# A change to a kernel

A Trainium2 kernel in Tile. Each change is traced through the code before it is run; then its result is given, and at the end why.

## The inputs

The reference program's inputs, by name, type and shape:

~~~text
x: float32 [2708, 512]
adj: int32 [2708, 2708]
L0_gnn_weight: float32 [512, 512]
L1_gnn_W_nb: float32 [512, 512]
L1_gnn_b_nb: float32 [512]
L1_gnn_W_line: float32 [512, 512]
L1_gnn_b_line: float32 [512]
L2_gnn_W: float32 [8, 512, 64]
L2_gnn_a1: float32 [8, 64]
L2_gnn_a2: float32 [8, 64]
L3_gnn_W_self: float32 [512, 512]
L3_gnn_b_self: float32 [512]
L3_gnn_W_nb: float32 [512, 512]
L3_gnn_b_nb: float32 [512]
L3_gnn_W_comb: float32 [1024, 512]
L3_gnn_b_comb: float32 [512]
~~~

## The kernel

This version passes the check below. Parts that the changes do not touch are left out, as marked.

~~~python
from contextlib import ExitStack
import concourse.bass as bass
import concourse.tile as tile
from concourse import bass_isa, mybir
from concourse.masks import make_identity
from concourse._compat import with_exitstack
F32 = mybir.dt.float32
F32R = mybir.dt.float32r
BF16 = mybir.dt.bfloat16
I32 = mybir.dt.int32
I8 = mybir.dt.int8
I16 = mybir.dt.int16
AF = mybir.ActivationFunctionType
ALU = mybir.AluOpType
AX = mybir.AxisListType
PSUM = bass.MemoryType.PSUM
DRAM = bass.MemoryType.DRAM
# ... lines 18 to 23 stand in the diff
SLOPE2 = 0.2
ABSENT, PRESENT, FIRST = -127.0, 1.0, 2.0
CLAMP = 1.0
F_MAX = 30.0
W_MAX = 1.0e10
TINY = 1.0e-30
@with_exitstack
def fast_layers(
    ctx: ExitStack,
    tc: tile.TileContext,
    x_in: bass.AP,
    adj: bass.AP,
    w0: bass.AP,
    w_nb1T: bass.AP,
    b_nb1: bass.AP,
    w_line1T: bass.AP,
    b_line1: bass.AP,
    w2: bass.AP,
    a1: bass.AP,
    a2: bass.AP,
    w_self: bass.AP,
    b_self: bass.AP,
    w_nb3: bass.AP,
# ... lines 47 to 51 left out
):
    nc = tc.nc
    N, D = x_in.shape
    H, _, O = w2.shape
    NC = -(-N // R)
    NF = D // P
    O1 = O + 1
    last_rows = N - (NC - 1) * R
    assert last_rows <= TAIL and TAIL + last_rows <= R
    def rows(c):
        return min(R, N - c * R)
    def move(engine, dst, src):
        if dst.shape[0] == last_rows:
            cut = last_rows // 16 * 16
            engine.dma_start(dst[:cut], src[:cut])
            engine.dma_start(dst[cut:], src[cut:])
        else:
            engine.dma_start(dst, src)
    sizes = [4, 4, 4, 4, 3, 3]
    assert sum(sizes) == NC
    groups = [list(range(sum(sizes[:g]), sum(sizes[: g + 1]))) for g in range(len(sizes))]
    KMAX = max(sizes)
    WG = KMAX * R
# ... lines 75 to 85 stand in the diff
    nc.gpsimd.memset(ident1, 1.0)
    nc.vector.tensor_copy(ident1[:, :R], ident[:, :R])
    ones = const.tile([P, 1], F32, name="ones")
    nc.gpsimd.memset(ones, 1.0)
    eps = const.tile([P, 1], F32, name="eps")
    nc.gpsimd.memset(eps, EPS)
    deg = const.tile([P, NC], F32, name="deg")
    nc.gpsimd.memset(deg, 1.0)
    ind = const.tile([P, NC], F32, name="ind")
    nc.gpsimd.memset(ind, 0.0)
    signs = const.tile([P, NC, len(groups)], F32, name="signs")
    nc.gpsimd.memset(signs, 0.0)
    limit = const.tile([P, 1], F32, name="limit")
    nc.gpsimd.memset(limit, NEIGHBORS - 0.5)
    f12 = const.tile([P, NC, 2 * H], F32, name="f12")
    nc.gpsimd.memset(f12, 0.0)
    index = const.tile([P, NC], F32, name="index")
    nc.gpsimd.iota(
        index, pattern=[[R, NC]], base=0, channel_multiplier=1, allow_small_or_imprecise_dtypes=True
    )
    nc.gpsimd.iota(
        index[TAIL:, NC - 1 :],
        pattern=[[0, 1]],
        base=(NC - 1) * R,
# ... lines 110 to 112 left out
    def load_weight(pool, src, name, tag=None, k=NF):
        w = pool.tile([P, k, src.shape[1]], F32, name=name, tag=tag or name)
        for i in range(k):
            nc.sync.dma_start(w[:, i], src[i * P : (i + 1) * P, :])
        return w
    def load_row(pool, src, name, tag=None):
        t = pool.tile([P, D], F32, name=name, tag=tag or name)
        nc.sync.dma_start(t, bass.AP(tensor=src.tensor, offset=src.offset, ap=[[0, P], [1, D]]))
# ... lines 121 to 124 left out
    def norm(xc, n):
# ... lines 126 to 129 left out
        rs = small.tile([P, 1], F32, name="ln_rs")
# ... lines 131 to 137 left out
    def relu_T(hn, n):
        pt = ps.tile([P, NF, R], F32, name="hT_ps", tag="ps")
# ... lines 140 to 144 left out
    def staged(count, *stages):
        for step in range(count + max(lag for lag, _ in stages)):
            for lag, fn in stages:
                if 0 <= step - lag < count:
                    fn(step - lag)
    def dense(src, product_of, twice=True, more=()):
        kept = {}
        def size(c):
            return R if twice else rows(c)
        def load(c):
            kept[c] = load_x(src, c, twice=twice)
        def normalize(c):
            kept[c] = kept[c], norm(kept[c], size(c))
        def transpose(c):
            kept[c] = kept[c][0], relu_T(kept[c][1], size(c))
        def multiply(c):
            product_of(c, *kept.pop(c), size(c))
        return (0, load), (1, normalize), (2, transpose), (3, multiply), *more
# ... lines 163 to 176 left out
    def load_x(src, c, name="x", pool=None, bufs=6, twice=False):
        n = rows(c)
        t = (pool or common).tile([P, D], F32, name=name, bufs=bufs)
        if twice and c == NC - 1:
            nc.gpsimd.memset(t[:R], 0.0)
            move(nc.sync, t[TAIL : TAIL + n, :], src[c * R : c * R + n, :])
        move(nc.sync, t[:n], src[c * R : c * R + n, :])
        return t
    bias3 = dram.tile([1, D], F32, name="bias3")
    fused = [dram.tile([D, D], F32, name=f"fused{i}") for i in range(2)]
    with tc.tile_pool(name="pre", bufs=2) as pre:
        ws = [load_weight(pre, w_self, "ws")]
# ... lines 189 to 196 left out
        for i in range(2):
            wsT = pre.tile([P, NF, D], F32, name="wsT")
            for f in range(NF):
                pt = ps.tile([P, NF, P], F32, name="wsT_ps", tag="ps")
                for k in range(NF):
                    nc.tensor.transpose(pt[:, k, :], ws[i][:, f, k * P : (k + 1) * P], ident)
                nc.scalar.copy(wsT[:, :, f * P : (f + 1) * P], pt)
            wf = pre.tile([P, NF, D], F32, name="wf")
            for f in range(NF):
                po = ps.tile([P, D], F32, name="fused_ps", tag="ps")
                for k in range(NF):
                    nc.tensor.matmul(
                        po,
                        wsT[:, k, f * P : (f + 1) * P],
                        wc[:, i * NF + k, :],
                        start=(k == 0),
                        stop=(k == NF - 1),
                    )
                nc.vector.tensor_copy(wf[:, f, :], po)
            nc.gpsimd.dma_start(fused[i].rearrange("(k p) o -> p k o", p=P), wf)
        part = pre.tile([P, D], F32, name="part", bufs=1)
        nc.vector.tensor_scalar(part, wc[:, 0, :], bcol[:, 0:1], None, op0=ALU.mult)
        for k in range(1, 2 * NF):
            nc.vector.scalar_tensor_tensor(
                part, wc[:, k, :], bcol[:, k : k + 1], part, op0=ALU.mult, op1=ALU.add
            )
        pb = ps.tile([P, D], F32, name="bias3_ps", tag="ps")
# ... lines 224 to 230 stand in the diff
        g, k = where[m]
        v = vT[g][:n, k, cs[0] * R : (cs[-1] + 1) * R]
        return v.rearrange("p (c r) -> p c r", r=R)
    def by_chunk(t, cs):
        return t[:, : len(cs) * R].rearrange("p (c r) -> p c r", r=R)
    def matmuls(acc, parts, weight, k, m):
        q = 2 if m < NC - 1 else 1
        for i in range(q):
            nc.tensor.matmul(
                acc[:R],
                weight[:, k * R : (k + 1) * R],
                parts[:, i, :],
# ... lines 243 to 245 left out
    def aggregate(weight_of, parts, before, after, lead=2):
        units = [(g, m) for g in range(len(groups)) for m in range(NC)]
        weight, loaded, acc = {}, {}, {}
        def make(i):
            g, m = units[i]
            weight[i] = weight_of(m, groups[g])
        def multiply(i):
            g, m = units[i]
            cs = groups[g]
            if m == 0:
                for c in cs:
                    acc[c] = ps.tile([P, D], F32, name="acc", tag="ps")
            for k, c in enumerate(cs):
                matmuls(acc[c], parts[m], weight[i], k, m)
            del weight[i]
            if m == NC // 2:
                loaded.update((c, before(c)) for c in cs)
            if g and m < len(groups[g - 1]):
                c = groups[g - 1][m]
                after(c, acc.pop(c), loaded.pop(c))
        staged(len(units), (0, make), (lead, multiply))
        for c in groups[-1]:
            after(c, acc.pop(c), loaded.pop(c))
    x1 = dram.tile([N, D], F32, name="x1")
    x2 = dram.tile([N, D], F32, name="x2")
    x3 = dram.tile([N, D], F32, name="x3")
# ... lines 272 to 278 stand in the diff
        def product0(c, xc, hT, n):
            po = ps.tile([P, D], F32, name="h0_ps", tag="ps")
            product(po, hT, w0s, n)
            h0[c] = halves(ring, po, c)
        with tc.tile_pool(name="l0", bufs=2) as wk:
            units = [(g, m) for g in range(len(groups)) for m in range(NC)]
            tiles, acc, sums, xs = {}, {}, {}, {}
            def load0(i):
                g, m = units[i]
                if i == 2 * NC:
                    l1_weights.extend(
                        load_weight(weights, w, name, tag="w")
                        for w, name in ((w_nb1T, "wn"), (w_line1T, "wl"))
                    )
                cs, n, gw = groups[g], rows(m), width(groups[g])
                ai = wk.tile([R, WG], I32, name="ai", bufs=4)
                block = adj[m * R : m * R + n, cs[0] * R : cs[0] * R + gw]
                if m == NC - 1:
                    nc.gpsimd.memset(ai[:, :gw], 0)
                    move(nc.sync, ai[TAIL : TAIL + n, :gw], block)
                move(nc.sync, ai[:n, :gw], block)
                tiles[i] = ai
            def count0(i):
# ... lines 302 to 321 left out
                sign = wk.tile([R, WG], BF16, name="sign", bufs=1)
                nc.scalar.activation(
# ... lines 324 to 327 left out
                    scale=-1.0,
# ... lines 329 to 331 left out
            def multiply0(i):
                g, m = units[i]
                cs, n = groups[g], rows(m)
                K = len(cs)
                ar, ab = tiles.pop(i)
                if m == 0:
                    for c in cs:
                        acc[c] = ps.tile([P, D], F32, name="acc", tag="ps")
                    sums[g] = wk.tile([R, KMAX, NC], F32, name="sums")
# ... lines 341 to 345 left out
                pt = ps.tile([P, KMAX, P], F32, name="vT_ps", tag="ps")
# ... lines 347 to 365 left out
                for k, c in enumerate(cs):
                    n = rows(c)
                    xc = xs.pop(c)
                    r = common.tile([P, D], F32, name="y", tag="t", bufs=3)
                    if k % 2:
                        nc.vector.tensor_scalar(
                            r[:n],
                            acc.pop(c)[:n],
# ... lines 374 to 376 left out
                            op1=ALU.mult,
                        )
                    else:
                        nc.scalar.activation(
                            r[:n], acc.pop(c)[:n], AF.Relu, scale=nrm[:n, k : k + 1]
                        )
                    nc.gpsimd.tensor_tensor(xc[:n], xc[:n], r[:n], ALU.add)
                    move(nc.scalar, x1[c * R : c * R + n, :], xc[:n])
            def first_dense(lag, fn):
                return lag, lambda i: fn(i) if i < NC else None
            staged(
                len(units),
                (0, load0),
                *[first_dense(lag, fn) for lag, fn in dense(x_in, product0)],
# ... lines 391 to 397 stand in the diff
        h1 = {}
        g, k = where[NC - 1]
        move(nc.sync, vT[g][TAIL : TAIL + last_rows, k, :], vT[g][:last_rows, k, :])
        rdeg = const.tile([P, NC], F32, name="rdeg")
        nc.vector.tensor_scalar(rdeg, deg, 1.0, None, op0=ALU.max)
        nc.vector.reciprocal(rdeg, rdeg)
        rcnt = const.tile([P, NC], F32, name="rcnt")
        nc.vector.tensor_scalar(rcnt, deg, float(NEIGHBORS), 1.0, op0=ALU.min, op1=ALU.max)
        nc.vector.reciprocal(rcnt, rcnt)
        last = const.tile([P, NC], F32, name="last")
        nc.vector.tensor_reduce(last, signs, AX.X, ALU.add)
        nc.vector.tensor_scalar(last, last, float(N), 0.5, op0=ALU.add, op1=ALU.mult)
        lastr = wk.tile([R, NC * R], I16, name="lastr")
        for k in range(0, NC, KMAX):
            pt = ps.tile([P, KMAX * R], F32, name="last_ps", tag="ps")
            for c in range(k, min(NC, k + KMAX)):
                nc.tensor.transpose(
                    pt[:R, (c - k) * R : (c - k + 1) * R],
                    last[:R, c : c + 1].to_broadcast([R, R]),
                    ident[:R, :R],
                )
            w = (min(NC, k + KMAX) - k) * R
            nc.scalar.copy(lastr[:, k * R : k * R + w], pt[:R, :w])
        def product1(c, xc, hT, size):
# ... lines 422 to 425 left out
            po = ps.tile([P, D], F32, name="line_ps", tag="ps")
# ... lines 427 to 434 left out
        staged(NC, *dense(x1, product1))
        w2s = weights.tile([P, NF, H, O], F32, name="w2s", tag="w")
        for f in range(NF):
            nc.sync.dma_start(w2s[:, f], w2[:, f * P : (f + 1) * P, :].rearrange("h p o -> p h o"))
        def weight1(m, cs):
            kt = wk.tile([R, WG], F32R, name="kt", bufs=3)
            nc.vector.scalar_tensor_tensor(
                by_chunk(kt, cs),
                lastr[:, cs[0] * R : (cs[-1] + 1) * R].rearrange("p (c r) -> p c r", r=R),
                index[:R, m : m + 1],
                pattern(m, cs),
                op0=ALU.is_ge,
                op1=ALU.mult,
            )
            return kt
        def after1(c, acc, xc):
            n = rows(c)
            y = common.tile([P, D], F32, name="y", tag="t", bufs=3)
            nc.vector.scalar_tensor_tensor(
                y[:n], acc[:n], rcnt[:n, c : c + 1], bn[:n], op0=ALU.mult, op1=ALU.add
            )
            nc.vector.scalar_tensor_tensor(
                y[:n], y[:n], SLOPE1, y[:n], op0=ALU.mult, op1=ALU.max
# ... lines 458 to 488 stand in the diff
                nc.vector.tensor_reduce(f[:n, i, :], t[:n], AX.X, ALU.add)
            nc.vector.tensor_scalar(
                f12[:n, c, :],
                f[:n].rearrange("p i h -> p (i h)"),
                F_MAX + 1.0,
                -F_MAX - 1.0,
                op0=ALU.min,
# ... lines 496 to 621 stand in the diff
        )
        h3 = {}
        def product3(c, xc, hT, size):
            n = rows(c)
            pn = ps.tile([P, D], F32, name="nb3_ps", tag="ps")
            product(pn, hT, wn, size)
            h3[c] = halves(ring, pn, c)
            po = ps.tile([P, D], F32, name="self_ps", tag="ps")
            product(po, hT, ws, size)
            y = common.tile([P, D], F32, name="y", tag="t", bufs=3)
# ... lines 632 to 637 stand in the diff
            return kt
        def before3(c):
            return load_x(x3, c), load_x(s3, c, name="sc", pool=wk, bufs=4)
        def after3(c, acc, loaded):
            n = rows(c)
            xc, sc = loaded
            nc.vector.scalar_tensor_tensor(
                sc[:n], acc[:n], rdeg[:n, c : c + 1], sc[:n], op0=ALU.mult, op1=ALU.add
            )
            nc.vector.scalar_tensor_tensor(
                xc[:n], sc[:n], 0.0, xc[:n], op0=ALU.max, op1=ALU.add
            )
            move(nc.scalar, out[c * R : c * R + n, :], xc[:n])
        aggregate(weight3, h3, before3, after3)
@with_exitstack
def general_layers(
    ctx: ExitStack,
    tc: tile.TileContext,
    x_in: bass.AP,
    adj: bass.AP,
    w0: bass.AP,
    w_nb1T: bass.AP,
# ... lines 660 to 672 left out
):
    nc = tc.nc
    N, D = x_in.shape
    H, _, O = w2.shape
    NC = -(-N // P)
    GW = 512
    NF = D // P
    JPG = GW // P
    def rows(c):
        return min(P, N - c * P)
    groups = [
# ... lines 684 to 686 left out
    const = ctx.enter_context(tc.tile_pool(name="const", bufs=1))
    xpool = ctx.enter_context(tc.tile_pool(name="xpool", bufs=1))
    small = ctx.enter_context(tc.tile_pool(name="small", bufs=3))
    ident = const.tile([P, P], F32, name="ident")
# ... lines 691 to 693 left out
    ones = const.tile([P, P], F32, name="ones")
# ... lines 695 to 697 left out
    deg = const.tile([P, NC], F32, name="deg")
# ... lines 699 to 703 left out
    vT = [xpool.tile([P, len(cs), N], I8, name=f"vT{g}") for g, (_, _, cs) in enumerate(groups)]
    def load_weight(pool, src, name, k=NF):
        w = pool.tile([P, k, src.shape[1]], F32, name=name)
        nc.scalar.dma_start(w, src.rearrange("(k p) o -> p k o", p=P))
        return w
    def load_row(pool, src, name):
        t = pool.tile([P, D], F32, name=name)
        nc.scalar.dma_start(t, bass.AP(tensor=src.tensor, offset=src.offset, ap=[[0, P], [1, D]]))
        return t
    def norm_relu(c, dst):
# ... lines 714 to 720 left out
        rs = small.tile([P, 1], F32, name="ln_rs")
# ... lines 722 to 724 left out
    def transpose_rows(pool, psum, src, n, tag):
        pt = psum.tile([P, NF, P], F32, name=f"{tag}_ps", tag="tr")
# ... lines 727 to 731 left out
    def spread(psum, dst, col, cs):
        for k in range(0, len(cs), JPG):
            part = cs[k : k + JPG]
            pt = psum.tile([P, JPG * P], F32, name="spread_ps", tag="tr")
# ... lines 736 to 748 left out
    with tc.tile_pool(name="l0c", bufs=1) as cp, tc.tile_pool(name="l0w", bufs=2) as wk, tc.tile_pool(
        name="l0acc", bufs=1, space=PSUM
    ) as pacc, tc.tile_pool(name="l0ps", bufs=2, space=PSUM) as ps:
        w0s = load_weight(cp, w0, "w0s")
        for g, (g0, gw, cs) in enumerate(groups):
            sup = [pacc.tile([P, GW], F32, name=f"sup{f}") for f in range(NF)]
            part = wk.tile([P, GW], F32, name="part")
            for m in range(NC):
# ... lines 757 to 775 left out
                mask = wk.tile([P, GW], BF16, name="mask")
# ... lines 777 to 794 left out
                pt = ps.tile([P, JPG, P], BF16, name="vt_ps", tag="tr")
# ... lines 796 to 826 left out
                r = wk.tile([P, D], F32, name="r0")
# ... lines 828 to 830 left out
    nc.vector.tensor_scalar(rdeg, deg, 1.0, None, op0=ALU.max)
    nc.vector.reciprocal(rdeg, rdeg)
    empty = const.tile([P, NC], F32, name="empty")
    nc.vector.tensor_scalar(empty, deg, 0.5, None, op0=ALU.is_lt)
    filled = const.tile([P, NC], F32, name="filled")
    nc.vector.tensor_scalar(filled, deg, 0.5, None, op0=ALU.is_gt)
    def aggregate(wk, pacc, g, level, after=None):
        g0, gw, _ = groups[g]
        agg = [pacc.tile([P, GW], F32, name=f"agg{f}") for f in range(NF)]
        for m in range(NC):
            n = rows(m)
            src = vT[m // JPG][:n, m % JPG, g0 : g0 + gw]
            kt = wk.tile([P, GW], F32, name="kt", bufs=3)
            nc.vector.tensor_scalar(kt[:n, :gw], src, level, None, op0=ALU.is_ge)
            if after is not None:
                after(src)
            for f in range(NF):
                nc.tensor.matmul(
                    agg[f][:, :gw],
                    h[:n, m, f * P : (f + 1) * P],
                    kt[:n, :gw],
                    start=(m == 0),
                    stop=(m == NC - 1),
                )
        return agg
    def mean(wk, ps, agg, g, col):
        _, gw, cs = groups[g]
        rb = wk.tile([P, GW], F32, name="rb", bufs=1)
# ... lines 859 to 863 left out
    with tc.tile_pool(name="l1c", bufs=1) as cp, tc.tile_pool(name="l1w", bufs=2) as wk, tc.tile_pool(
        name="l1acc", bufs=1, space=PSUM
    ) as pacc, tc.tile_pool(name="l1ps", bufs=2, space=PSUM) as ps:
        wl = load_weight(cp, w_line1T, "wl")
        wn = load_weight(cp, w_nb1T, "wn")
# ... lines 869 to 871 left out
        nc.vector.tensor_scalar(rcnt, deg, float(NEIGHBORS), 1.0, op0=ALU.min, op1=ALU.max)
# ... lines 873 to 877 left out
        for g, (g0, gw, cs) in enumerate(groups):
# ... lines 879 to 902 left out
    O1 = O + 1
    with tc.tile_pool(name="l2c", bufs=1) as cp:
        wh = cp.tile([P, NC, H, O1], F32, name="wh")
# ... lines 906 to 908 left out
        f2 = cp.tile([P, NC, H], F32, name="f2")
# ... lines 910 to 914 left out
        with tc.tile_pool(name="l2p", bufs=1) as pp, tc.tile_pool(name="l2pw", bufs=2) as wk, tc.tile_pool(
            name="l2pps", bufs=2, space=PSUM
        ) as ps:
            w2s = pp.tile([P, NF, H, O], F32, name="w2s")
# ... lines 919 to 964 left out
        cuts = [round(i * NC / NG2) for i in range(NG2 + 1)]
        WMAX = max(b - a for a, b in zip(cuts, cuts[1:])) * P
        NPC = 2
# ... lines 968 to 970 left out
        with tc.tile_pool(name="l2w", bufs=1) as wk, tc.tile_pool(
            name="l2acc", bufs=2, space=PSUM
        ) as pacc, tc.tile_pool(name="l2ps", bufs=4, space=PSUM) as ps:
            def width(cs):
                return min(N, (cs[-1] + 1) * P) - cs[0] * P
            def pattern(m, c0, w):
                return vT[m // JPG][: rows(m), m % JPG, c0 * P : c0 * P + w]
# ... lines 978 to 1043 left out
            def finish(item, acc):
                c0, cs, hd = item
                w, K = width(cs), len(cs)
                ot = wk.tile([O1, WMAX], F32, name="ot")
                for p, lo, hi in pieces(w):
                    nc.scalar.copy(ot[:, lo:hi], acc[p][:, : hi - lo])
                u = wk.tile([P, K, O1], F32, name="u")
                for k in range(0, K, JPG):
                    part = cs[k : k + JPG]
                    pt = ps.tile([P, JPG, O1], F32, name="out_ps", tag="tr")
                    for j, c in enumerate(part):
                        n = rows(c)
                        nc.tensor.transpose(
                            pt[:n, j, :], ot[:, (k + j) * P : (k + j) * P + n], ident[:O1, :O1]
                        )
                        nc.vector.scalar_tensor_tensor(
                            u[:n, k + j, :],
                            whsum[:n, hd, :],
                            empty[:n, c : c + 1],
                            pt[:n, j, :],
                            op0=ALU.mult,
                            op1=ALU.add,
                        )
                rs = wk.tile([P, K, 1], F32, name="rs")
                y = wk.tile([P, K, O], F32, name="y")
                e = wk.tile([P, K, O], F32, name="e")
                th = wk.tile([P, K, O], F32, name="th")
                for k, q, n in runs(cs):
                    s = slice(k, k + q)
                    xs = x[:n, c0 + k : c0 + k + q, hd * O : (hd + 1) * O]
                    nc.vector.reciprocal(rs[:n, s], u[:n, s, O:O1])
                    nc.vector.tensor_tensor(
                        y[:n, s], u[:n, s, :O], rs[:n, s].to_broadcast([n, q, O]), ALU.mult
                    )
                    nc.vector.tensor_scalar(e[:n, s], y[:n, s], 0.0, None, op0=ALU.min)
                    nc.scalar.activation(th[:n, s], e[:n, s], AF.Tanh, scale=0.5)
                    nc.scalar.activation(e[:n, s], e[:n, s], AF.Exp)
                    nc.vector.scalar_tensor_tensor(
                        e[:n, s], e[:n, s], 1.0, th[:n, s], op0=ALU.add, op1=ALU.mult
                    )
                    nc.vector.scalar_tensor_tensor(
                        e[:n, s], y[:n, s], 0.0, e[:n, s], op0=ALU.max, op1=ALU.add
                    )
                    nc.gpsimd.tensor_tensor(xs, xs, e[:n, s], ALU.add)
# ... lines 1088 to 1112 left out
    with tc.tile_pool(name="l3h", bufs=1) as hp3, tc.tile_pool(name="l3c", bufs=1) as cp, tc.tile_pool(
        name="l3w", bufs=1
    ) as wk, tc.tile_pool(name="l3acc", bufs=1, space=PSUM) as pacc, tc.tile_pool(
# ... lines 1116 to 1118 left out
        ws = load_weight(cp, w_self, "ws")
        wn = load_weight(cp, w_nb3, "wn3")
# ... lines 1121 to 1128 left out
        for g, (g0, gw, cs) in enumerate(groups):
# ... lines 1130 to 1172 left out
    with tc.tile_pool(name="verdict", bufs=1) as pool:
        verdict = pool.tile([1, 1], I32, name="verdict")
# ... lines 1175 to 1184 left out
def kernel(**inputs):
# ... lines 1186 to 1189 left out
    arrays, args = {}, []
    for name in _INS:
# ... lines 1192 to 1194 left out
        args.append(
            nc.dram_tensor(f"in_{name}", a.shape, mybir.dt.from_np(a.dtype), kind="ExternalInput").ap()
        )
    shape = arrays["in_x"].shape
# ... lines 1199 to 1203 left out
~~~

## The check

Each version is built for the chip and then run in the instruction-level simulator with its race detector on. The run must end, and the outputs must be finite and agree with the reference within bounds. A version can fail by a data race, a semaphore race, a deadlock, NaN or inf, wrong values, a read of memory that it has not written, or a refusal by the build. The simulator fills memory that was never written with NaN and refuses most reads of bytes that still belong to an earlier tile. Tile gives a tile its slot at its first write; tiles of one tag take their slots in the order in which the code first writes them, while other ready work may be reordered; a deadlock over slots is found when the kernel is built.

## Change 1, to the kernel above

~~~diff
--- before.py
+++ after.py
@@ -18,6 +18,7 @@
 P = 128
 R = 126
 TAIL = 64
+RING = 14
 EPS = 1e-5
 NEIGHBORS = 64
 SLOPE1 = 0.01
@@ -75,11 +76,16 @@
     def width(cs):
         return min(N, (cs[-1] + 1) * R) - cs[0] * R
     const = ctx.enter_context(tc.tile_pool(name="const", bufs=1))
-    common = ctx.enter_context(tc.tile_pool(name="common", bufs=2))
     small = ctx.enter_context(tc.tile_pool(name="small", bufs=4))
     weights = ctx.enter_context(tc.tile_pool(name="weights", bufs=2))
     dram = ctx.enter_context(tc.tile_pool(name="dram", bufs=1, space=DRAM))
-    ps = ctx.enter_context(tc.tile_pool(name="ps", bufs=8, space=PSUM))
+    def open_front():
+        nonlocal front, common, ps
+        front = ctx.enter_context(ExitStack())
+        common = front.enter_context(tc.tile_pool(name="common", bufs=2, reuse_waits="tile"))
+        ps = front.enter_context(tc.tile_pool(name="ps", bufs=8, space=PSUM, reuse_waits="tile"))
+    front = common = ps = None
+    open_front()
     ident = const.tile([P, P], F32, name="ident")
     make_identity(nc, ident)
     ident1 = const.tile([P, P], BF16, name="ident1")
@@ -224,7 +230,7 @@
         nc.tensor.matmul(pb[:1], ones, part, start=True, stop=True)
         nc.vector.tensor_tensor(bc[:1], pb[:1], bc[:1], ALU.add)
         nc.gpsimd.dma_start(bias3, bc[:1])
-    vpool = ctx.enter_context(tc.tile_pool(name="vpool", bufs=1))
+    vpool = ctx.enter_context(tc.tile_pool(name="vpool", bufs=1, side="right"))
     vT = [vpool.tile([R, len(cs), NC * R], I8, name=f"vT{g}") for g, cs in enumerate(groups)]
     where = {c: (g, k) for g, cs in enumerate(groups) for k, c in enumerate(cs)}
     def pattern(m, cs, n=R):
@@ -272,7 +278,7 @@
     s3 = dram.tile([N, D], F32, name="s3")
     rT = dram.tile([H, NC * R], F32, name="rT")
     with ExitStack() as ring_ctx:
-        ring = ring_ctx.enter_context(tc.tile_pool(name="ring", bufs=NC - 1))
+        ring = ring_ctx.enter_context(tc.tile_pool(name="ring", bufs=NC - 1, side="right"))
         w0s = load_weight(weights, w0, "w0s", tag="w")
         h0 = {}
         l1_weights = []
@@ -391,7 +397,7 @@
                 (3, count0),
                 (4, multiply0),
             )
-        wk = ring_ctx.enter_context(tc.tile_pool(name="l1", bufs=1))
+        wk = ring_ctx.enter_context(tc.tile_pool(name="l1", bufs=1, side="right"))
         bl = load_row(wk, b_line1, "bl")
         bn = load_row(wk, b_nb1, "bn")
         wn, wl = l1_weights
@@ -458,31 +464,74 @@
             )
             nc.gpsimd.tensor_tensor(xc[:n], xc[:n], y[:n], ALU.add)
             move(nc.scalar, x2[c * R : c * R + n, :], xc[:n])
-        aggregate(weight1, h1, lambda c: load_x(x1, c), after1)
-    with tc.tile_pool(name="l2", bufs=1) as cp:
-        l2p = ExitStack()
-        pp = l2p.enter_context(tc.tile_pool(name="l2p", bufs=2))
-        wh = cp.tile([R, NC, H, O1], F32, name="wh")
-        nc.gpsimd.memset(wh[:, :, :, O:O1].rearrange("p c h o -> p c (h o)"), 1.0)
-        ef = cp.tile([R, NC, H], F32, name="ef")
-        eg = cp.tile([R, NC, H], F32, name="eg")
+        wmax = const.tile([P, 2], F32, name="wmax")
+        def before1(c):
+            if c == 2 * KMAX:
+                for i, op in enumerate((ALU.max, ALU.min)):
+                    nc.vector.tensor_reduce(
+                        wmax[:, i : i + 1], w2s.rearrange("p f h o -> p (f h o)"), AX.X, op
+                    )
+            return load_x(x1, c)
+        aggregate(weight1, h1, before1, after1)
+    HP = H // 2
+    W1 = 2 * O1
+    l2 = ExitStack()
+    wk = l2.enter_context(tc.tile_pool(name="l2", bufs=1, side="right"))
+    whd = dram.tile([NC * R, H * O1], F32, name="whd")
+    scales = wk.tile([R, HP, NC, 4], F32, name="scales")
+    u = wk.tile([R, NC, H], F32, name="u")
+    pairs = [(p, i) for p in range(HP) for i in range(NC // 2)]
+    tables = {}
+    built = {}
+    def build_product(p, i, parts):
+        raw = wk.tile([R, 2, 4, O1], F32, name="raw", bufs=2)
+        for k, src in parts:
+            q = src.shape[1] // 2
+            nc.gpsimd.tensor_tensor(
+                raw[:, k : k + q].rearrange("p m (h e) o -> p (m h) e o", e=2),
+                src.unsqueeze(2).to_broadcast([R, 2 * q, 2, O1]),
+                scales[:, p, 2 * i + k : 2 * i + k + q, :]
+                .rearrange("p m (h e) -> p (m h) e", e=2)
+                .unsqueeze(3)
+                .to_broadcast([R, 2 * q, 2, O1]),
+                ALU.mult,
+            )
+        built[p, i] = raw
+    def build_first(p, i):
+        t = wk.tile([R, 2, 4, 2, O1], F32R, name="table", bufs=RING)
+        nc.scalar.copy(
+            t[:, :, :, 0, :].rearrange("p m e o -> p (m e) o"),
+            built[p, i].rearrange("p m e o -> p (m e) o"),
+        )
+        tables[p, i] = t
+    def build_second(p, i, eng):
+        t = tables[p, i]
+        v = t.rearrange("p m e q o -> p (m e) q o")
+        eng.tensor_tensor(
+            v[:, :, 1, :],
+            built.pop((p, i)).rearrange("p m e o -> p (m e) o"),
+            v[:, :, 0, :].bitcast(F32),
+            ALU.subtract,
+        )
+        tables[p, i] = t.rearrange("p m e q o -> p m (e q o)")
+    with tc.tile_pool(name="l2p", bufs=2) as pp:
+        whs = [pp.tile([R, H, O1], F32, name=f"wh{i}", bufs=1) for i in range(4)]
+        for t in whs:
+            nc.gpsimd.memset(t, 1.0)
         ar = [load_row(pp, a, f"arow{i}") for i, a in enumerate((a1, a2))]
-        wmax = small.tile([P, 2], F32, name="wmax")
-        for i, op in enumerate((ALU.max, ALU.min)):
-            nc.vector.tensor_reduce(
-                wmax[:, i : i + 1], w2s.rearrange("p f h o -> p (f h o)"), AX.X, op
-            )
         def product2(c, xc, hT, n):
             po = ps.tile([P, D], F32, name="wh_ps", tag="ps")
             product(po, hT, w2s.rearrange("p f h o -> p f (h o)"), n)
-            nc.scalar.copy(wh[:n, c, :, :O], po[:n].rearrange("p (h o) -> p h o", h=H))
+            wh = whs[c % 4]
+            nc.scalar.copy(wh[:n, :, :O], po[:n].rearrange("p (h o) -> p h o", h=H))
+            nc.sync.dma_start(whd[c * R : (c + 1) * R, :], wh.rearrange("p h o -> p (h o)"))
             f = small.tile([P, 2, H], F32, name="f")
             for i in range(2):
-                t = pp.tile([R, H, O], F32, name="wh_a", bufs=4)
+                t = pp.tile([R, H, O], F32, name="wh_a", bufs=2)
                 eng = nc.gpsimd if i else nc.vector
                 eng.tensor_tensor(
                     t[:n],
-                    wh[:n, c, :, :O],
+                    wh[:n, :, :O],
                     ar[i][:n].rearrange("p (h o) -> p h o", h=H),
                     ALU.mult,
                 )
@@ -496,126 +545,297 @@
                 op1=ALU.max,
             )
         def row2(c):
-            n = rows(c)
             pf = ps.tile([P, R], F32, name="f_ps", tag="ps")
             nc.tensor.transpose(pf[:H], f12[:R, c, :H], ident[:R, :R])
             row = pp.tile([H, R], F32, name="row")
-            nc.scalar.copy(row, pf[:H])
+            nc.scalar.mul(row, pf[:H], -1.0)
             nc.scalar.dma_start(rT[:, c * R : (c + 1) * R], row)
-        staged(NC, *dense(x2, product2, False, [(5, row2)]))
-        nc.scalar.activation(ef, f12[:R, :, H:], AF.Exp)
-        nc.scalar.activation(eg, f12[:R, :, H:], AF.Exp, scale=SLOPE2)
-        bad = const.tile([P, 7], F32, name="bad")
-        nc.vector.tensor_reduce(bad[:, 0:1], ind, AX.X, ALU.add)
-        nc.vector.tensor_reduce(bad[:, 1:2], deg, AX.X, ALU.add)
-        nc.vector.tensor_tensor(bad[:, 0:1], bad[:, 0:1], bad[:, 1:2], ALU.subtract)
-        nc.vector.tensor_reduce(bad[:, 2:3], deg, AX.X, ALU.min)
-        nc.vector.tensor_scalar(bad[:, 2:3], bad[:, 2:3], 0.5, None, op0=ALU.is_lt)
-        for i, (op, over, sign) in enumerate(((ALU.max, ALU.is_gt, 1), (ALU.min, ALU.is_lt, -1))):
-            f = bad[:, 3 + i : 4 + i]
-            nc.vector.tensor_reduce(f, f12.rearrange("p c h -> p (c h)"), AX.X, op)
-            nc.vector.tensor_scalar(f, f, sign * F_MAX, None, op0=over)
-            nc.vector.tensor_scalar(
-                bad[:, 5 + i : 6 + i], wmax[:, i : i + 1], sign * W_MAX, None, op0=over
-            )
-        nc.vector.tensor_reduce(bad[:, 1:2], bad[:, 2:], AX.X, ALU.max)
-        pv = ps.tile([P, 2], F32, name="verdict_ps", tag="ps")
-        nc.tensor.matmul(pv[:1], ones, bad[:, 0:2], start=True, stop=True)
-        differ = small.tile([1, 2], F32, name="differ")
-        nc.vector.tensor_scalar(
-            differ[:, 0:1], pv[:1, 0:1], float(N - P * NC), None, op0=ALU.not_equal
+        def tables2(c):
+            if c % 2 == 0:
+                return
+            f2 = f12[:R, c - 1 : c + 1, H:].rearrange("p c (h e) -> p c h e", e=2)
+            for e, scale in ((slice(0, 4, 3), 1.0), (slice(1, 3), SLOPE2)):
+                nc.scalar.activation(
+                    scales[:, :, c - 1 : c + 1, e].rearrange("p h c e -> p c h e"),
+                    f2,
+                    AF.Exp,
+                    scale=scale,
+                )
+            build_product(0, c // 2, [(k, whs[(c - 1 + k) % 4][:, :2, :]) for k in range(2)])
+        def first2(c):
+            if c % 2:
+                build_first(0, c // 2)
+                build_second(0, c // 2, nc.gpsimd)
+        staged(
+            NC, *dense(x2, product2, False, [(5, row2), (5, tables2), (6, first2)])
         )
-        nc.vector.tensor_copy(differ[:, 1:2], pv[:1, 1:2])
-        nc.vector.tensor_tensor(verdict, differ[:, 0:1], differ[:, 1:2], ALU.add)
-        ws = load_weight(weights, fused[0], "wfs", tag="w")
-        wn = load_weight(weights, fused[1], "wfn", tag="w")
-        l2p.close()
-        l2w = ExitStack()
-        wk = l2w.enter_context(tc.tile_pool(name="l2w", bufs=2))
-        cuts = [round(i * NC / 3) for i in range(4)]
-        spans = [list(range(a, b)) for a, b in zip(cuts, cuts[1:])]
-        WM = max(len(cs) for cs in spans) * R
-        HALF = KMAX
-        def finish(cs, hd, acc):
+        nc.scalar.activation(u, f12[:R, :, :H], AF.Exp, scale=1.0 - SLOPE2)
+    ws = load_weight(weights, fused[0], "wfs", tag="w")
+    wn = load_weight(weights, fused[1], "wfn", tag="w")
+    front.close()
+    sizes2 = [6, 6, 5, 5]
+    assert sum(sizes2) == NC
+    spans = [list(range(sum(sizes2[:g]), sum(sizes2[: g + 1]))) for g in range(len(sizes2))]
+    SM = max(sizes2)
+    wide = [(p, cs) for p in range(HP) for cs in spans]
+    units = [(p, cs, e) for p, cs in wide for e in range(2)]
+    UNITS = len(units)
+    PIECE = 2
+    pieces = [
+        (t, k, cs[k : k + PIECE]) for t, (p, cs) in enumerate(wide) for k in range(0, len(cs), PIECE)
+    ]
+    blocks = [(j, g) for j in range(len(pieces)) for g in range(len(groups))]
+    with ExitStack() as stack:
+        at = stack.enter_context(tc.tile_pool(name="att", bufs=1, reuse_waits="tile"))
+        pe = stack.enter_context(tc.tile_pool(name="pe", bufs=3, space=PSUM, reuse_waits="tile"))
+        pg = stack.enter_context(tc.tile_pool(name="pg", bufs=1, space=PSUM, reuse_waits="tile"))
+        row, mask, block, acc, sums, whole, accg = {}, {}, {}, {}, {}, {}, {}
+        def load_rows(n):
+            p, cs, e = units[n]
+            W = len(cs) * R
+            row[n] = at.tile([R, SM * R], F32, name="rb", bufs=2)
+            src = rT[2 * p + e : 2 * p + e + 1, cs[0] * R : cs[0] * R + W]
+            nc.sync.dma_start(
+                row[n][:, :W],
+                bass.AP(tensor=src.tensor, offset=src.offset, ap=[[0, R], [1, W]]),
+            )
+        def make_mask(i):
+            n, m = divmod(i, NC)
+            p, cs, e = units[n]
+            q = rows(m)
+            mask[i] = at.tile([R, SM * R], F32R, name="mask", bufs=5)
+            nc.vector.scalar_tensor_tensor(
+                by_chunk(mask[i], cs)[:q],
+                by_chunk(row[n], cs)[:q],
+                f12[:q, m, H + 2 * p + e : H + 2 * p + e + 1],
+                pattern(m, cs, q),
+                op0=ALU.is_lt,
+                op1=ALU.mult,
+            )
+        def multiply(i):
+            n, m = divmod(i, NC)
+            p, cs, e = units[n]
+            q = rows(m)
+            if m == 0:
+                acc[n] = [
+                    pe.tile([P, 2, 512], F32, name="acc2") for _ in range(0, len(cs), 2)
+                ]
+            for k in range(len(cs)):
+                nc.tensor.matmul(
+                    acc[n][k // 2][:R, k % 2, : 2 * W1],
+                    mask[i][:q, k * R : (k + 1) * R],
+                    tables[p, m // 2][:q, m % 2, 2 * e * W1 : 2 * (e + 1) * W1],
+                    start=(m == 0),
+                    stop=(m == NC - 1),
+                )
+            del mask[i]
+        def evict(n):
+            p, cs, e = units[n]
+            t = at.tile([R, SM, 2, 2, O1], F32, name=f"sums{e}")
+            flat = t.rearrange("p c g q o -> p c g (q o)")
+            for k, c in enumerate(cs):
+                a = acc[n][k // 2]
+                nc.scalar.activation(
+                    flat[:, k, 0],
+                    a[:R, k % 2, e * W1 : (e + 1) * W1],
+                    AF.Copy,
+                    scale=u[:, c, 2 * p + e : 2 * p + e + 1],
+                )
+                if k % 2 or c == cs[-1]:
+                    nc.scalar.copy(
+                        flat[:, k - k % 2 : k + 1, 1],
+                        a[:R, : k % 2 + 1, (1 - e) * W1 : (2 - e) * W1],
+                    )
+            del acc[n]
+            sums[n] = t
+        def make_block(b):
+            j, g = blocks[b]
+            cs = pieces[j][2]
+            K = len(groups[g])
+            block[b] = at.tile([R, KMAX, PIECE * R], F32R, name="block", bufs=3)
+            nc.scalar.copy(
+                block[b][:, :K, : len(cs) * R], vT[g][:, :, cs[0] * R : (cs[-1] + 1) * R]
+            )
+        blocked = [0]
+        def multiply_adj(i):
+            j, m = divmod(i, NC)
+            t, k0, cs = pieces[j]
+            p, _ = wide[t]
+            q = rows(m)
+            g, gk = where[m]
+            b = j * len(groups) + g
+            while blocked[0] <= min(b + 2, len(blocks) - 1):
+                make_block(blocked[0])
+                blocked[0] += 1
+            if m == 0:
+                accg[j] = pg.tile([P, PIECE, 512], F32, name="accg")
+            for k in range(len(cs)):
+                nc.tensor.matmul(
+                    accg[j][:R, k, : 2 * W1],
+                    block[b][:q, gk, k * R : (k + 1) * R],
+                    tables[p, m // 2][:q, m % 2, W1 : 3 * W1],
+                    start=(m == 0),
+                    stop=(m == NC - 1),
+                )
+            if m == NC - 1:
+                if k0 == 0:
+                    whole[t] = at.tile([R, SM, 2, 2, O1], F32, name="whole")
+                nc.scalar.copy(
+                    whole[t].rearrange("p c h q o -> p c (h q o)")[:, k0 : k0 + len(cs)],
+                    accg.pop(j)[:R, : len(cs), : 2 * W1],
+                )
+        y, parts, xs, exps = {}, {}, {}, {}
+        def sum_up(t):
+            p, cs = wide[t]
+            y[t] = at.tile([R, SM, 2, O1], F32, name="y2")
+            parts[t] = [(k, min(3, len(cs) - k)) for k in range(0, len(cs), 3)]
+            for e in range(2):
+                s = sums[2 * t + e].rearrange("p c g q o -> p c g (q o)")
+                w = whole[t].rearrange("p c h q o -> p c h (q o)")
+                for k, q in parts[t]:
+                    v = slice(k, k + q)
+                    nc.gpsimd.tensor_tensor(s[:, v, 1], w[:, v, e], s[:, v, 1], ALU.subtract)
+            for e in range(2):
+                s = sums[2 * t + e].rearrange("p c g q o -> p c g (q o)")
+                for k, q in parts[t]:
+                    v = slice(k, k + q)
+                    nc.gpsimd.tensor_tensor(s[:, v, 0], s[:, v, 0], s[:, v, 1], ALU.add)
+            for e in range(2):
+                s = sums.pop(2 * t + e)
+                for k, q in parts[t]:
+                    v = slice(k, k + q)
+                    nc.gpsimd.tensor_tensor(y[t][:, v, e], s[:, v, 0, 0], s[:, v, 0, 1], ALU.add)
+            del whole[t]
+        def load_res(t):
+            p, cs = wide[t]
+            for k, q in parts[t]:
+                xs[t, k] = at.tile([R, 3, 2 * O], F32, name="xs2", bufs=2)
+                for i, w, n, src in rows_of(x2, p, cs, k, q):
+                    nc.sync.dma_start(xs[t, k][:n, i : i + w], src)
+        def rows_of(x, p, cs, k, q):
+            full = sum(rows(c) == R for c in cs[k : k + q])
+            for i, w, n in ([(0, full, R)] if full else []) + [
+                (i, 1, rows(cs[k + i])) for i in range(full, q)
+            ]:
+                r0 = cs[k + i] * R
+                src = x[r0 : r0 + (w - 1) * R + n, 2 * p * O : 2 * (p + 1) * O]
+                yield i, w, n, src.rearrange("(c r) o -> r c o", r=n)
+        def divide(t):
+            p, cs = wide[t]
             K = len(cs)
-            y = wk.tile([R, K, O], F32, name="y2")
-            for i, a in enumerate(acc):
-                part = cs[i * HALF : (i + 1) * HALF]
-                q = len(part)
-                ot = wk.tile([O1, HALF * R], F32, name="ot")
-                nc.scalar.copy(ot[:, : q * R], a[:O1, : q * R])
-                pt = ps.tile([P, HALF, O1], F32, name="out_ps", tag="ps")
-                for k in range(q):
-                    nc.tensor.transpose(pt[:R, k, :], ot[:, k * R : (k + 1) * R], ident[:O1, :O1])
-                rs = small.tile([R, HALF, 1], F32, name="rs2")
-                nc.vector.tensor_scalar(rs[:, :q], pt[:R, :q, O:O1], TINY, None, op0=ALU.max)
-                nc.vector.reciprocal(rs[:, :q], rs[:, :q])
-                nc.vector.tensor_tensor(
-                    y[:, i * HALF : i * HALF + q],
-                    pt[:R, :q, :O],
-                    rs[:, :q].to_broadcast([R, q, O]),
+            rs = at.tile([R, SM, 2, 1], F32, name="rs2", bufs=2)
+            nc.vector.tensor_scalar(rs[:, :K], y[t][:, :K, :, O:], TINY, None, op0=ALU.max)
+            nc.vector.reciprocal(rs[:, :K], rs[:, :K])
+            for k, q in parts[t]:
+                v = slice(k, k + q)
+                nc.gpsimd.tensor_tensor(
+                    y[t][:, v, :, :O],
+                    y[t][:, v, :, :O],
+                    rs[:, v].to_broadcast([R, q, 2, O]),
                     ALU.mult,
                 )
-            e = wk.tile([R, K, O], F32, name="e2")
-            nc.vector.tensor_scalar(e, y, 0.0, None, op0=ALU.min)
-            th = wk.tile([R, K, O], F32, name="th2")
-            nc.scalar.activation(th, e, AF.Tanh, scale=0.5)
-            nc.scalar.activation(e, e, AF.Exp)
-            nc.vector.scalar_tensor_tensor(e, e, 1.0, th, op0=ALU.add, op1=ALU.mult)
-            nc.vector.scalar_tensor_tensor(e, y, 0.0, e, op0=ALU.max, op1=ALU.add)
-            full = sum(rows(c) == R for c in cs)
-            for k, q, n in ([(0, full, R)] if full else []) + [
-                (k, 1, rows(cs[k])) for k in range(full, K)
-            ]:
-                r0 = cs[k] * R
-                xs = wk.tile([R, K, O], F32, name="xs2")
-                def at(x):
-                    return x[r0 : r0 + (q - 1) * R + n, hd * O : (hd + 1) * O].rearrange(
-                        "(c r) o -> r c o", r=n
-                    )
-                nc.sync.dma_start(xs[:n, :q], at(x2))
-                nc.gpsimd.tensor_tensor(xs[:n, :q], xs[:n, :q], e[:n, k : k + q], ALU.add)
-                nc.scalar.dma_start(at(x3), xs[:n, :q])
-        for cs in spans:
-            W = len(cs) * R
-            for hd in range(H):
-                rb = wk.tile([R, WM], F32, name="rb")
-                src = rT[hd : hd + 1, cs[0] * R : cs[0] * R + W]
-                nc.sync.dma_start(
-                    rb[:, :W],
-                    bass.AP(tensor=src.tensor, offset=src.offset, ap=[[0, R], [1, W]]),
-                )
-                nc.scalar.activation(rb[:, :W], rb[:, :W], AF.Exp, scale=1.0 - SLOPE2)
-                acc = [
-                    ps.tile([P, 512], F32, name="att", tag="ps")
-                    for _ in range(0, len(cs), HALF)
-                ]
-                for m in range(NC):
-                    n = rows(m)
-                    t = wk.tile([R, WM], F32, name="t2", bufs=5)
-                    nc.scalar.activation(
-                        t[:n, :W], rb[:n, :W], AF.Copy, scale=ef[:n, m, hd : hd + 1]
-                    )
-                    nc.vector.scalar_tensor_tensor(
-                        by_chunk(t, cs)[:n],
-                        by_chunk(t, cs)[:n],
-                        eg[:n, m, hd : hd + 1],
-                        pattern(m, cs, n),
-                        op0=ALU.max,
-                        op1=ALU.mult,
-                    )
-                    for i, a in enumerate(acc):
-                        lo, hi = i * HALF * R, min(W, (i + 1) * HALF * R)
-                        nc.tensor.matmul(
-                            a[:O1, : hi - lo],
-                            wh[:n, m, hd, :],
-                            t[:n, lo:hi],
-                            start=(m == 0),
-                            stop=(m == NC - 1),
-                        )
-                finish(cs, hd, acc)
-        l2w.close()
-    with tc.tile_pool(name="ring3", bufs=NC - 1) as ring, tc.tile_pool(name="l3", bufs=2) as wk:
+        def elu(t, part):
+            k, q = parts[t][part]
+            v = y[t][:, k : k + q, :, :O]
+            z = at.tile([R, 3, 2, O], F32, name="z2")
+            th = at.tile([R, 3, 2, O], F32, name="th2")
+            nc.scalar.activation(z[:, :q], v, AF.Relu, scale=-1.0)
+            nc.scalar.activation(v, v, AF.Relu)
+            nc.scalar.activation(th[:, :q], z[:, :q], AF.Tanh, scale=-0.5)
+            nc.scalar.activation(z[:, :q], z[:, :q], AF.Exp, scale=-1.0)
+            exps[t, k] = z, th
+        def store(t, part):
+            p, cs = wide[t]
+            k, q = parts[t][part]
+            z, th = exps.pop((t, k))
+            x = xs.pop((t, k))
+            nc.vector.scalar_tensor_tensor(
+                z[:, :q], z[:, :q], 1.0, th[:, :q], op0=ALU.add, op1=ALU.mult
+            )
+            for i, w, n, dst in rows_of(x3, p, cs, k, q):
+                v = x[:n, i : i + w].rearrange("p c (h o) -> p c h o", h=2)
+                nc.gpsimd.tensor_tensor(v, v, y[t][:n, k + i : k + i + w, :, :O], ALU.add)
+                nc.gpsimd.tensor_tensor(v, v, z[:n, i : i + w], ALU.add)
+                nc.scalar.dma_start(dst, x[:n, i : i + w])
+        plan = {}
+        def at_step(i, fn, *args):
+            plan.setdefault(i, []).append((fn, args))
+        def load_pair(p, i):
+            t = at.tile([R, 2, 2, O1], F32, name="whp", bufs=2)
+            src = whd[2 * i * R : 2 * (i + 1) * R, 2 * p * O1 : 2 * (p + 1) * O1]
+            nc.sync.dma_start(
+                t.rearrange("p m h o -> p m (h o)"), src.rearrange("(m r) o -> r m o", r=R)
+            )
+            built[p, i] = t
+        def product_of(p, i):
+            t = built.pop((p, i))
+            build_product(p, i, [(0, t.rearrange("p m h o -> p (m h) o"))])
+        for n in range(1, UNITS):
+            at_step(max(0, (n - 1) * NC + 3), load_rows, n)
+        for p in range(1, HP):
+            e0 = (2 * len(spans) * p - 1) * NC
+            spare = RING - NC // 2
+            for i in range(NC // 2):
+                free = e0 + 2 * (i - spare) + 2 if i >= spare else e0 - 4 * (spare - i)
+                at_step(free - 12, load_pair, p, i)
+                at_step(free - 3, product_of, p, i)
+                at_step(free + 1, build_first, p, i)
+                at_step(
+                    free + 2,
+                    build_second,
+                    p,
+                    i,
+                    nc.vector if i >= spare and (i - spare) % 2 else nc.gpsimd,
+                )
+        STEPS = UNITS * NC
+        for t in range(len(wide)):
+            e0 = 2 * NC * (t + 1)
+            for lag, fn, args in (
+                (1, sum_up, ()),
+                (10, load_res, ()),
+                (18, divide, ()),
+                (24, elu, (0,)),
+                (27, store, (0,)),
+                (28, elu, (1,)),
+                (31, store, (1,)),
+            ):
+                at_step(e0 + lag, fn, t, *args)
+        BURST, AHEAD, GAP = 9, 2, 2
+        per_unit = len(pieces) * NC // UNITS
+        done = [0]
+        held = [-GAP]
+        def fill(i, target):
+            while done[0] < min(target, len(pieces) * NC) and i >= held[0] + GAP:
+                multiply_adj(done[0])
+                done[0] += 1
+                if done[0] % NC == 0:
+                    held[0] = i
+        LEAD = 4
+        load_rows(0)
+        for i in range(LEAD):
+            make_mask(i)
+        fill(0, BURST + AHEAD)
+        for i in range(STEPS):
+            for fn, args in plan.pop(i, ()):
+                fn(*args)
+            if i + LEAD < STEPS:
+                make_mask(i + LEAD)
+            multiply(i)
+            n, m = divmod(i, NC)
+            base = per_unit * n + AHEAD + BURST
+            fill(i, base + (per_unit - BURST) * (m + 1) // NC)
+            if m == NC - 1:
+                evict(n)
+                fill(i + GAP, base + per_unit)
+        for i in sorted(plan):
+            for fn, args in plan[i]:
+                fn(*args)
+    l2.close()
+    open_front()
+    with (
+        tc.tile_pool(name="ring3", bufs=NC - 1, side="right", reuse_waits="tile") as ring,
+        tc.tile_pool(name="l3", bufs=2, side="right", reuse_waits="tile") as wk,
+    ):
         b3 = wk.tile([P, D], F32, name="b3", bufs=1)
         nc.sync.dma_start(
             b3, bass.AP(tensor=bias3.tensor, offset=bias3.offset, ap=[[0, P], [1, D]])
@@ -632,6 +852,28 @@
             nc.vector.tensor_tensor(y[:n], po[:n], b3[:n], ALU.add)
             move(nc.scalar, s3[c * R : c * R + n, :], y[:n])
         staged(NC, *dense(x3, product3))
+        bad = const.tile([P, 7], F32, name="bad")
+        nc.vector.tensor_reduce(bad[:, 0:1], ind, AX.X, ALU.add)
+        nc.vector.tensor_reduce(bad[:, 1:2], deg, AX.X, ALU.add)
+        nc.vector.tensor_tensor(bad[:, 0:1], bad[:, 0:1], bad[:, 1:2], ALU.subtract)
+        nc.vector.tensor_reduce(bad[:, 2:3], deg, AX.X, ALU.min)
+        nc.vector.tensor_scalar(bad[:, 2:3], bad[:, 2:3], 0.5, None, op0=ALU.is_lt)
+        for i, (op, over, sign) in enumerate(((ALU.max, ALU.is_gt, 1), (ALU.min, ALU.is_lt, -1))):
+            f = bad[:, 3 + i : 4 + i]
+            nc.vector.tensor_reduce(f, f12.rearrange("p c h -> p (c h)"), AX.X, op)
+            nc.vector.tensor_scalar(f, f, sign * F_MAX, None, op0=over)
+            nc.vector.tensor_scalar(
+                bad[:, 5 + i : 6 + i], wmax[:, i : i + 1], sign * W_MAX, None, op0=over
+            )
+        nc.vector.tensor_reduce(bad[:, 1:2], bad[:, 2:], AX.X, ALU.max)
+        pv = ps.tile([P, 2], F32, name="verdict_ps", tag="ps")
+        nc.tensor.matmul(pv[:1], ones, bad[:, 0:2], start=True, stop=True)
+        differ = small.tile([1, 2], F32, name="differ")
+        nc.vector.tensor_scalar(
+            differ[:, 0:1], pv[:1, 0:1], float(N - P * NC), None, op0=ALU.not_equal
+        )
+        nc.vector.tensor_copy(differ[:, 1:2], pv[:1, 1:2])
+        nc.vector.tensor_tensor(verdict, differ[:, 0:1], differ[:, 1:2], ALU.add)
         def weight3(m, cs):
             kt = wk.tile([R, WG], F32R, name="kt3", bufs=3)
             nc.vector.tensor_copy(by_chunk(kt, cs), pattern(m, cs))
~~~

### Trace

1. Hunks in order.
 - `RING = 14` is added.
 - `common` and `ps` move into a closable `front`, with `reuse_waits="tile"`.
 - `vpool`, `ring` and `l1` go to `side="right"`.
 - `wmax` becomes a const tile, reduced in `before1`.
 - Layer 2 gains DRAM `whd`, right pool `l2` (`scales`, `u`, `raw` bufs 2, `table` bufs 14) and `l2p` (`wh0..3`). `row2` negates.
 - `front` closes and `att`, `pe` (3), `pg` (1) open; masks, blocks, evictions and a step plan follow.
 - `l2` closes, `front` reopens, and `ring3`/`l3` go right.
 - The verdict block moves into layer 3.

2. Numbers. `sum(sizes) == NC` gives NC = 22, and `last_rows <= 62`. The output width is D = H·O. With O = 32, O1 = 33, W1 = 66 and one matmul writes 2·W1 = 132 columns. With O = 64 it writes 260. Both fit in a bank.

3. Pool nesting. Left holds const, small, weights, common, then l2p. Right holds vpool, ring, l1. `ring_ctx` closes before `l2` opens on the right, and `l2p` closes before `front.close()`, so each close takes the top of its side. `nonlocal front, common, ps` binds, because `front = common = ps = None` stands in the same function. Helpers such as `load_x` look `common` up when called, so they see the reopened pool.

4. PSUM. With `front` closed, `pe` holds 3 tiles of `[P, 2, 512]` F32, or 4096 B each: 6 banks. `pg` holds one: 2 banks. The total is 8. A unit takes 3 tiles for 6 or 5 chunks. Each chunk has its own bank (`k % 2`), so every `start=(m == 0)` clears only its own group. Zero regions are a bank by quadrants per the Trainium skill's PSUM page, so no group loses bits.

5. SBUF at O = 32: vT is 22·2772 = 60,984 B and tables are 14·2112 = 29,568 B. The att pool has masks 15,120, rows 6,048, blocks 12,096, sums 6,336, and about 8 KB more. The sum is near 140 KB of about 208 KiB. At O = 64 it gains about 40 KB and still fits.

6. `whs` reuse. In one step `multiply(s-3)` writes `whs[(s-3)%4]`, and `tables2(s-5)` later reads chunks s-6 and s-5. Is any overwritten? s-3 to s-6 are four distinct residues, so none is. The last chunk leaves rows 62.. stale from c = 17, or ones. These are finite, and the matmuls use `[:q]` with q = rows(21). `whd` is therefore fully written too.

7. Algebra. `slice(0, 4, 3)` gives columns 0 and 3 exp(f2); columns 1 and 2 get exp(0.2·f2). Table order is pos0, neg0, neg1, pos1. For e = 0 the mask product is (pos, neg); for e = 1 it is (neg, pos). `evict` scales `e*W1` by u = exp(0.8·f1), which is pos in both cases, and copies `(1-e)*W1`, neg. `multiply_adj` reads `W1 : 3*W1`, neg0 and neg1. `sum_up` forms whole minus masked neg, then adds pos. The mask is -f1 < f2, consistent with the negated row. All edges positive leaves only rounding residue; there pos is at least neg, so it stays relatively small. The hi/lo split keeps F32R products near fp32.

8. ELU: z = relu(-y), th = tanh(-z/2), and (exp(-z)+1)·th = exp(-z)-1. Then relu(y) and x2 are added. This is correct.

9. Masks. At step i, `make_mask(i+4)` precedes `multiply(i)`, so i..i+4 are five live masks against bufs 5. Rows: `load_rows(n)` runs at 22(n-1)+3, while the last mask of n-2 was made at 22(n-1)-5. Two suffice.

10. Blocks. Work on b makes up to b+2, whose slot came from b-1, already fully read in program order. `accg` has one slot, and the copy out is written at m = 21 before piece j+1 starts.

11. Adjacency pace. Pieces per pair are 3·4 = 12, so per_unit = 12·22/8 = 33. At the end of unit 2t+1 the target is 66t+77, past 66(t+1), so `whole[t]` exists for `sum_up` at e0+1. `whole[t+1]` is first written near m = 10 of the next unit, after that read.

12. Table ring, pair 1. e0 = 7·22 = 154 and spare = 3. Table (1,3) is `build_first` at free+1 = 157 and takes the slot of (0,0). Are all readers of (0,0) written before? Unit 6 ends with `fill(155, 242)`, and 242 is a multiple of 22, so `held[0]` = 155 and filling resumes at 157. Items 242 and 243, which read (0,0), are therefore written after the plan of step 157 runs.

13. Is that a cycle? `build_first(1,3)` waits on PE items 242 and 243. These need block 66, made when work reached b = 64; the `accg` copy of piece 10, earlier; and tables (0,0). None needs a table of pair 1 or a later ACT instruction. Blocks 67 and 68 are needed only for later chunks. The wait is forward but acyclic, and ready matmuls may be placed ahead. For i = 4, build at 159, items 244 and 245 were written at 157.

14. `raw`, bufs 2. `product_of(5)` is at 157, before `build_second(3)` at 158, which releases raw 3, both on GpSimd. It is the same kind of wait. `build_second(3)` needs only table (1,3), which comes from step 13. It is not a first write of `raw`, so it may go ahead. Loads of `whp` (i = 5 at 148, `product_of(3)` at 153) likewise wait on a product that needs nothing from later loads. No loop appears.

15. Lookup before build: adjacency items 264..274 come at step 175 with tables (1,0..5). Table (1,10) is built at 171 and 172. Every key exists.

16. Padding. `make_block` reads all R rows of vT. Earlier `pattern(m, cs)` reads all R too; the writing lines are left out. `f12` is memset, so `u`, `scales` and `rT` are finite, and `TINY` bounds the divisor.

17. Engine rules. GpSimd operands are all SBUF, with three free dims after (m h) merges. `wmax` reads `w2s` at c = 8, before `ws`/`wn` take its slot. `x3` stores cover 126 rows, then 62 via `rows_of`.

18. Weighing. No certain fault emerges. The riskiest access is `build_first(1,3)` reusing the slot of table (0,0) before its last readers are written. It closes because `multiply_adj(242)` and `multiply_adj(243)` depend only on block 66, tables (0,0) and an earlier `accg` copy. The residual risk is a slot deadlock. The forecast is a pass.

Verdict before the run: it passes the check (chance of passing: 77 in 100).

### Result

The version passed the check. It also gave the right result on a Trainium2 chip.

## Why change 1 passed

A near version read memory that it had not written, or went out of bounds:

~~~text
RuntimeError: Attempt to read data for sbuf tensor xs2_10194 (id: 1869) accessed memory that's potentially conflicting with
  - xs2_9584 (line 712, id: 1765)
~~~

From that version to this one:

~~~diff
--- before.py
+++ after.py
@@ -711,7 +711,7 @@
             for k, q in parts[t]:
                 xs[t, k] = at.tile([R, 3, 2 * O], F32, name="xs2", bufs=2)
-                for dst, src in rows_of(x2, xs[t, k], p, cs, k, q):
-                    nc.sync.dma_start(dst, src)
-        def rows_of(x, tile_, p, cs, k, q):
+                for i, w, n, src in rows_of(x2, p, cs, k, q):
+                    nc.sync.dma_start(xs[t, k][:n, i : i + w], src)
+        def rows_of(x, p, cs, k, q):
             full = sum(rows(c) == R for c in cs[k : k + q])
             for i, w, n in ([(0, full, R)] if full else []) + [
@@ -720,5 +720,5 @@
                 r0 = cs[k + i] * R
                 src = x[r0 : r0 + (w - 1) * R + n, 2 * p * O : 2 * (p + 1) * O]
-                yield tile_[:n, i : i + w], src.rearrange("(c r) o -> r c o", r=n)
+                yield i, w, n, src.rearrange("(c r) o -> r c o", r=n)
         def divide(t):
             p, cs = wide[t]
@@ -753,9 +753,9 @@
                 z[:, :q], z[:, :q], 1.0, th[:, :q], op0=ALU.add, op1=ALU.mult
             )
-            v = x[:, :q].rearrange("p c (h o) -> p c h o", h=2)
-            nc.gpsimd.tensor_tensor(v, v, y[t][:, k : k + q, :, :O], ALU.add)
-            nc.gpsimd.tensor_tensor(v, v, z[:, :q], ALU.add)
-            for src, dst in rows_of(x3, x, p, cs, k, q):
-                nc.scalar.dma_start(dst, src)
+            for i, w, n, dst in rows_of(x3, p, cs, k, q):
+                v = x[:n, i : i + w].rearrange("p c (h o) -> p c h o", h=2)
+                nc.gpsimd.tensor_tensor(v, v, y[t][:n, k + i : k + i + w, :, :O], ALU.add)
+                nc.gpsimd.tensor_tensor(v, v, z[:n, i : i + w], ALU.add)
+                nc.scalar.dma_start(dst, x[:n, i : i + w])
         plan = {}
         def at_step(i, fn, *args):
~~~

The tightest place is the last part of each head pair. `sizes2` gives the last span five chunks, 17 to 21, so `parts` is (0, 3) and (3, 2). In the second part `full` is 1: `rows_of` yields chunk 20 with R = 126 rows, then chunk 21 with `rows(21)`, at most 62 by the assert. `load_res` writes only `[:n, i : i + w]`, so in chunk 21's column the partitions from `rows(21)` up of the `xs2` tile are never written.

The near version then ran its adds on `x[:, :q]`, all 126 partitions. With `bufs=2`, those partitions still belong to an earlier `xs2` tile, and the message names exactly that: a read of `xs2_10194` in conflict with `xs2_9584`. It does not name the reading instruction; likely it is the first GpSimd add.

The passing version takes `v = x[:n, i : i + w]` inside the same loop over `rows_of`, so each add reads exactly the rectangle that a load wrote, and the store sends the same one. `y` and `z` were not at risk, being computed over all R partitions.

The deciding rule comes from the message and the check's statement: the simulator refuses most reads of bytes that still belong to an earlier tile. The lost rows were never stored to `x3`. A chip run of the near version: not run.

The trace in hindsight. The trace never tested the place where the near version failed. Step 17 follows only the store, "x3 stores cover 126 rows, then 62 via rows_of", and does not compare the GpSimd adds on `xs2` with the partitions loaded. The 62 is exact, since `last_rows` is 2708 - 21·126, though the printed assert gives only an upper bound; step 6's "rows 62.." shares it. Steps 2 and 5 rest on assumed O, and step 16 leaves the vT writer open.

The numbers of steps 11 to 15 recount: 66t+77, e0 = 154, items 242 and 243, table (1,10) at 171 and 172. Their open doubt, a slot deadlock from table (0,0) being read by later-written items, is settled for this build by the pass.

To carry over. When a pooled tile is loaded in rectangles of differing row counts for a short last chunk, compare the partitions of each later read, in-place adds included, with those the loads wrote, not only the range finally stored.
